# Score-mask seeding in the attention kernel: the opening mask matmul gives way to ScalarE writes into the PSUM accumulators

A Trainium2 kernel in raw Bass, reviewed for correctness before it was run.

## The reference

~~~python
import numpy as np
import jax
import jax.numpy as jnp
def _softmax(x, axis=-1):
    return jax.nn.softmax(x, axis=axis)
def _gelu(x):
    return jax.nn.gelu(x, approximate=True)
def _silu(x):
    return jax.nn.silu(x)
def _sigmoid(x):
    return jax.nn.sigmoid(x)
def _layernorm(x, axis=-1, eps=1e-05):
    m = jnp.mean(x, axis=axis, keepdims=True)
    v = jnp.var(x, axis=axis, keepdims=True)
    return (x - m) / jnp.sqrt(v + eps)
def _scatter_add(tgt, idx, src, axis=0):
    return tgt.at[idx].add(src)
def _segment_sum(src, seg, n):
    return jax.ops.segment_sum(src, seg, n)
kernel_name = 'mk_xattn_seq_d1_seqx_r2_9019f8'
def setup_inputs(seed: int=0):
    np.random.seed(seed)
    _w = jnp.asarray
    def _rec_inputs():
        import jax
        import jax.numpy as jnp
        _rk = jax.random.key(seed)
        x = -0.0003929 + 0.9999 * jax.random.normal(jax.random.fold_in(_rk, 1), (8, 1024, 1024), jnp.float32)
        _lenS = 1024 - jax.random.randint(jax.random.fold_in(_rk, 7), (8,), 0, max(1, 1024 // 4) + 1, jnp.int32)
        _lenS2 = 64 - jax.random.randint(jax.random.fold_in(_rk, 8), (8,), 0, max(1, 64 // 4) + 1, jnp.int32)
        _ctx_2048P = jax.random.normal(jax.random.fold_in(_rk, 11), (8, 16, 1024), jnp.float32)
        _ctx_2048c = jax.random.dirichlet(jax.random.fold_in(_rk, 511), 0.3 * jnp.ones((16,), jnp.float32), (8, 64))
        _ctx_2048t = jnp.einsum('bsk,bkd->bsd', _ctx_2048c, _ctx_2048P)
        _ctx_2048t = _ctx_2048t * jax.lax.rsqrt(jnp.mean(jnp.square(_ctx_2048t)) + 1e-12) * 0.953939
        ctx_2048 = -8.57375e-05 + 0.999917 * (_ctx_2048t + 0.3 * jax.random.normal(jax.random.fold_in(_rk, 611), (8, 64, 1024), jnp.float32))
        _validS = jnp.arange(1024)[None, :] < _lenS[:, None]
        _validS2 = jnp.arange(64)[None, :] < _lenS2[:, None]
        _causal = jnp.tril(jnp.ones((1024, 1024), dtype=bool))
        mask_BxS2_bf1 = jnp.ones((8, 64), dtype=bool)
        return (x, ctx_2048, mask_BxS2_bf1)
    x, ctx_2048, mask_BxS2_bf1 = _rec_inputs()
    def _L0_xattn_setup():
        import jax, jax.numpy as jnp
        import numpy as np
        HIDDEN = 1024
        HEADS = 16
        HEAD_DIM = HIDDEN // HEADS
        LN_EPS = 1e-05
        GATE_INIT = 0.5
        def _layer_norm(x, gamma, beta):
            mu = jnp.mean(x, axis=-1, keepdims=True)
            var = jnp.mean(jnp.square(x - mu), axis=-1, keepdims=True)
            return (x - mu) * jax.lax.rsqrt(var + LN_EPS) * gamma + beta
        key = jax.random.key(seed)
        ks = jax.random.split(key, 8)
        B, T_TEXT, T_AUDIO = (4, 1024, 750)
        s = 0.02
        return {'hidden_states': jax.random.normal(ks[0], (B, T_TEXT, HIDDEN), jnp.float32), 'audio_kv': jax.random.normal(ks[1], (B, T_AUDIO, HIDDEN), jnp.float32), 'audio_attention_mask': jnp.ones((B, T_AUDIO), dtype=bool), 'Wq': jax.random.normal(ks[2], (HIDDEN, HIDDEN), jnp.float32) * s, 'Wk': jax.random.normal(ks[3], (HIDDEN, HIDDEN), jnp.float32) * s, 'Wv': jax.random.normal(ks[4], (HIDDEN, HIDDEN), jnp.float32) * s, 'Wo': jax.random.normal(ks[5], (HIDDEN, HIDDEN), jnp.float32) * s, 'ln_gamma': jnp.ones((HIDDEN,), jnp.float32), 'ln_beta': jnp.zeros((HIDDEN,), jnp.float32), 'gate': jnp.array([GATE_INIT], jnp.float32)}
    _L0_xattn_all = _L0_xattn_setup()
    _L0_xattn_in = {k: v for k, v in _L0_xattn_all.items() if k in ('Wq', 'Wk', 'Wv', 'Wo', 'ln_gamma', 'ln_beta', 'gate')}
    del _L0_xattn_all
    return {'x': x, 'ctx_2048': ctx_2048, 'mask_BxS2_bf1': mask_BxS2_bf1, 'L0_xattn_Wq': _L0_xattn_in['Wq'], 'L0_xattn_Wk': _L0_xattn_in['Wk'], 'L0_xattn_Wv': _L0_xattn_in['Wv'], 'L0_xattn_Wo': _L0_xattn_in['Wo'], 'L0_xattn_ln_gamma': _L0_xattn_in['ln_gamma'], 'L0_xattn_ln_beta': _L0_xattn_in['ln_beta'], 'L0_xattn_gate': _L0_xattn_in['gate']}
def reference(x, ctx_2048, mask_BxS2_bf1, L0_xattn_Wq, L0_xattn_Wk, L0_xattn_Wv, L0_xattn_Wo, L0_xattn_ln_gamma, L0_xattn_ln_beta, L0_xattn_gate):
    import jax
    import jax.numpy as jnp
    def _L0_xattn_ref(hidden_states, audio_kv, audio_attention_mask, Wq, Wk, Wv, Wo, ln_gamma, ln_beta, gate):
        import jax, jax.numpy as jnp
        import numpy as np
        HIDDEN = 1024
        HEADS = 16
        HEAD_DIM = HIDDEN // HEADS
        LN_EPS = 1e-05
        GATE_INIT = 0.5
        def _layer_norm(x, gamma, beta):
            mu = jnp.mean(x, axis=-1, keepdims=True)
            var = jnp.mean(jnp.square(x - mu), axis=-1, keepdims=True)
            return (x - mu) * jax.lax.rsqrt(var + LN_EPS) * gamma + beta
        B, Tt, D = hidden_states.shape
        Ta = audio_kv.shape[1]
        scale = HEAD_DIM ** (-0.5)
        a = _layer_norm(audio_kv, ln_gamma, ln_beta)
        Q = (hidden_states @ Wq.T).reshape(B, Tt, HEADS, HEAD_DIM).transpose(0, 2, 1, 3)
        K = (a @ Wk.T).reshape(B, Ta, HEADS, HEAD_DIM).transpose(0, 2, 1, 3)
        V = (a @ Wv.T).reshape(B, Ta, HEADS, HEAD_DIM).transpose(0, 2, 1, 3)
        scores = jnp.einsum('bhtd,bhsd->bhts', Q, K) * scale
        mask = audio_attention_mask[:, None, None, :]
        scores = jnp.where(mask, scores, jnp.float32(-jnp.inf))
        attn = jax.nn.softmax(scores, axis=-1)
        out = jnp.einsum('bhts,bhsd->bhtd', attn, V)
        out = out.transpose(0, 2, 1, 3).reshape(B, Tt, D)
        out = out @ Wo.T
        return hidden_states + jnp.tanh(gate) * out
    x = _L0_xattn_ref(x, ctx_2048, mask_BxS2_bf1, L0_xattn_Wq, L0_xattn_Wk, L0_xattn_Wv, L0_xattn_Wo, L0_xattn_ln_gamma, L0_xattn_ln_beta, L0_xattn_gate)
    return x
_drawn_inputs = setup_inputs
def setup_inputs(seed=0):
    import zlib
    import numpy as np
    out = dict(_drawn_inputs(seed))
    spreads = {'L0_xattn_ln_gamma': (1.0, 0.6), 'L0_xattn_ln_beta': (0.0, 0.428)}
    factors = {'L0_xattn_Wq': 3.727, 'L0_xattn_Wk': 3.745}
    for name, (base, spread) in spreads.items():
        noise = np.random.default_rng([zlib.crc32(name.encode()), seed]).standard_normal(out[name].shape)
        drawn = base * np.exp(spread * noise) if base else spread * noise
        out[name] = jnp.asarray(drawn.astype(out[name].dtype))
    for name, factor in factors.items():
        out[name] = (out[name] * factor).astype(out[name].dtype)
    return out
~~~

## The kernel before

This version passed the check below.

Parts that the change does not touch are left out, as marked.

~~~python
from contextlib import ExitStack
import concourse.bass as bass
from concourse import mybir
ALU = mybir.AluOpType
ACT = mybir.ActivationFunctionType
AX = mybir.AxisListType
F32 = mybir.dt.float32
F32R = mybir.dt.float32r
U8 = mybir.dt.uint8
P = 128
EPS = 1e-5
HEAD = 64
BIG = 2.0 ** 100
KIB = 1024
def xattn_kernel(nc, x, x_t, ctx_x, mask, wq_b, wk_t, wv_t, wo_t, gamma, beta, gate, out):
    rows, D = x.shape
    B, S = mask.shape
    T = rows // B
    NC = D // P
    CT = B * S // P
    HC = NC // 2
    HD = D // 2
    HT = 512
    assert T == 1024 and D == 1024 and B == 8 and S == 64
    ROUNDS = 2 * B
    STEPS = 14 * ROUNDS
    P1, P5, P6, P3, P7, P2, P4 = range(7)
    QW = 256
    PROBS = 12
    m_scr = nc.dram_tensor("m_scratch", [B, D, D], F32, kind="Internal").ap()
    s_scr = nc.dram_tensor("s_scratch", [rows, D], F32, kind="Internal").ap()
    v_scr = nc.dram_tensor("v_scratch", [2, B * S, D], F32, kind="Internal").ap()
    wo_scr = nc.dram_tensor("wo_split_scratch", [7, P, 2, HC, HD], F32, kind="Internal").ap()
    with ExitStack() as ctx:
        ARENA = 218
        arena = ctx.enter_context(nc.sbuf_tensor("arena", [P, ARENA * KIB], U8))
# ... lines 37 to 39 left out
        def sb(name, shape, dt=F32):
            return ctx.enter_context(nc.sbuf_tensor(name, shape, dt))
        def sem(name):
            return ctx.enter_context(nc.semaphore(name))
        def sems(name, n):
            return [sem(f"{name}{i}") for i in range(n)]
        banks = ctx.enter_context(nc.psum_tensor("banks", [P, 8, 512], F32))
# ... lines 47 to 55 left out
        wo_quarter = at("wo_quarter", 200, [P, 2, 4, QW])
        wo_sum = at("wo_sum", 208, [P, 4, QW])
        wo_ring = at("wo_ring", 212, [P, 3, 2, QW], F32R)
        w_raw = [at("w_raw0", 0, [P, 8, HD]), at("w_raw1", 200, [P, 8, HD])]
        w_ring = at("w_ring", 16, [P, 8, 2, HD], F32R)
        k_half = [at(f"k_half{h}", 48 + 16 * h, [P, 2, HC, B * S], F32R) for h in range(2)]
        v_out = at("v_out", 48, [P, 2, CT, HD], F32R)
        a_parts = at("a_parts", 80, [P, 2, NC, B * S], F32R)
        ctx_n = at("ctx_n", 184, [P, CT, D])
        a_scaled_t = at("a_scaled_t", 152, [P, NC, B * S])
        m_stage = [at("m_stage0", 184, [P, B, HD]), at("m_stage1", 152, [P, B, HD]), at("m_stage2", 168, [P, B, HD])]
        ident = sb("ident", [P, P])
        ones_row = sb("ones_row", [P, P], F32R)
        mask_mov = sb("mask_mov", [P, NC, S], F32R)
        mask_off = nc.sbuf_base - NC * S * 4
        mask_f = nc.alloc_sbuf_tensor_at("mask_f", [P, B, S], F32, offset=mask_off)
        mask_u8 = sb("mask_u8", [P, B, S], U8)
        gamma_s = sb("gamma_s", [P, NC])
        beta_s = sb("beta_s", [P, NC])
        gate_s = sb("gate_s", [P, 1])
        tanh_gate = sb("tanh_gate", [P, 1])
        neg_half = sb("neg_half", [P, 1])
        stats = sb("stats", [P, CT, 2, 6])
        mean_var = sb("mean_var", [P, CT, 2])
        var_eps = sb("var_eps", [P, CT])
        rstd = sb("rstd", [P, CT])
        some_key = sb("some_key", [P, B])
        key_rec = sb("key_rec", [P, B])
        v_scale = sb("v_scale", [P, CT])
        neg_max = sb("neg_max", [P, 2, 8])
        row_sum = sb("row_sum", [P, 2, 8])
        row_rec = sb("row_rec", [P, 2, 8])
        consts_in = sem("consts_in")
        ident_zero = sem("ident_zero")
        ident_made = sem("ident_made")
        rows_zeroed = sem("rows_zeroed")
        mask_step = sem("mask_step")
        gate_ready = sem("gate_ready")
        ctx_in = sems("ctx_in", CT)
        stats_made = sem("stats_made")
        mean_made = sem("mean_made")
        var_added = sem("var_added")
        rstd_made = sem("rstd_made")
        normed = sem("normed")
        a_transposed = sem("a_transposed")
        a_scaled = sem("a_scaled")
        ctx_hi_made = sem("ctx_hi_made")
        ctx_lo_made = sem("ctx_lo_made")
# ... lines 104 to 151 left out
        o_made = sem("o_made")
        def wait(eng, s, value):
            if value > 0:
                eng.wait_ge(s, value)
        others = [("K", 1, c) for c in range(2, NC)] + [("V", half, c) for half in range(2) for c in range(NC)]
        TURNS = [[("K", 0, c)] for c in range(NC)] + [[("K", 1, 0)], [("K", 1, 1)]]
# ... lines 158 to 162 left out
        OPS = [op for turn in TURNS for op in turn]
        ITEMS = len(OPS)
        GROUPS = 2 * NC
        LEAD = 4
# ... lines 167 to 180 left out
        A_QUAD = {P1: (0, 0), P2: (0, 1), P4: (1, 1)}
        A_SUM = {P5: 0, P6: 1, P3: 0, P7: 1}
        A_SUM_NO = {P5: 1, P6: 2, P3: 3, P7: 4}
        TARGET = {P1: 0, P5: 3, P6: 1, P3: 1, P7: 3, P2: 0, P4: 2}
        FIRST_USE = (P1, P5, P6, P4)
        ON_F = (P5, P3, P2)
        B_HOME = {P1: 0, P5: 0, P6: 0, P3: 2, P7: 1, P2: 2, P4: 2}
# ... lines 188 to 217 left out
        REFILL = (8, 8, 9, 10, 11, 11, 12, 12, 13, 14, 16, 16, 17, 18)
# ... lines 219 to 233 left out
        WO_ORDER = (P1, P5, P7, P6, P3, P2, P4)
        WO_PIECES = 7 * 8
# ... lines 236 to 252 left out
        UNITS = 8 * ROUNDS
        MAX, EXP, SUM = 0, 2, 4
# ... lines 255 to 271 left out
        def _(sp):
            def load_weight(w):
                wait(sp, w_lo_made, w - 15)
                sp.dma_start(raw_item(w), weight_item(w)).then_inc(w_in[w % 16], 16)
            def load_wo_quarter(i):
# ... lines 277 to 291 left out
            def load_x(y):
                n, half = y // 2, y % 2
                b, blk = n // 2, n % 2
                src = x_t[b * D + half * HD:b * D + (half + 1) * HD, blk * HT:(blk + 1) * HT]
                sp.dma_start(xq[:, y % 3], src.rearrange("(c p) t -> p c t", p=P)).then_inc(x_in[y % 3], 16)
            def load_b(slot, rnd, half, nh):
                src = m_scr[rnd, half * HD:(half + 1) * HD, nh * HD:(nh + 1) * HD]
                sp.dma_start(b_raw[:, slot], src.rearrange("(c p) n -> p c n", p=P)).then_inc(b_in[slot], 16)
            def store_m(i):
                half, c = i // NC, i % NC
                rows_, cols = slice(c * P, (c + 1) * P), slice(half * HD, (half + 1) * HD)
                sp.wait_ge(m_copied_a, 4 * i + 4)
                sp.wait_ge(m_copied_b, 4 * i + 4)
                first = m_stage[i % 3][:, 0, :]
                if half == 0 and c >= HC:
# ... lines 307 to 322 left out
            sp.dma_start(gate_s[:], gate.partition_broadcast(P)).then_inc(consts_in, 16)
            sp.dma_start(mask_u8[:], mask.partition_broadcast(P)).then_inc(consts_in, 16)
            for w in range(16):
                load_weight(w)
# ... lines 327 to 342 left out
            def load_s(u):
# ... lines 344 to 354 left out
                src = s_scr[base:base + HT, j * P:(j + 1) * P].rearrange("(t i) n -> i t n", i=P)
                sp.dma_start(prob(u).rearrange("p (t n) -> p t n", t=4), src).then_inc(s_in[u % PROBS], 16)
            def load_v(b, g):
                for h in range(2):
                    rr = slice(h * HEAD, (h + 1) * HEAD)
                    for part in range(2):
                        src = v_scr[part, b * S:(b + 1) * S, 2 * g * P:(2 * g + 2) * P].rearrange(
                            "s (g e) -> s g e", g=2)[:, :, rr]
                        sp.dma_start(v_diag[rr, part, 2 * g:2 * g + 2, rr].bitcast(F32), src).then_inc(v_in[g], 16)
            def store_quad(n, q):
                sp.dma_start(quad_rows(s_scr if n < ROUNDS else out, n, q), c_out[:, q]).then_inc(q_stored[q], 16)
# ... lines 366 to 368 left out
            def after_product(n, k):
# ... lines 370 to 372 left out
                if k == P3:
                    sp.wait_ge(added, done + 1 if scores_round else done)
                    store_quad(n, 1)
                if k == P7:
                    sp.wait_ge(added, done + 2 if scores_round else done)
                    store_quad(n, 3)
                    if ROUNDS <= nxt < 2 * ROUNDS:
                        load_quad(nxt, 1)
                if k == P2:
                    sp.wait_ge(added, done + 3 if scores_round else done)
                    store_quad(n, 0)
                    if ROUNDS <= nxt < 2 * ROUNDS:
                        load_quad(nxt, 3)
                if k == P4:
                    if scores_round:
                        sp.wait_ge(copied, 4 * n + 4)
                    else:
                        sp.wait_ge(added, done)
                    store_quad(n, 2)
                if k == P1 and ROUNDS <= n < 2 * ROUNDS:
                    load_quad(n, 2)
            def load_wo_part(k, c):
                if c == 0:
                    sp.wait_ge(item_done, 2 * (14 * (B - 1) + 7 + k + 1))
                if k == 0 and c == 0:
                    for i in range(3):
# ... lines 399 to 458 left out
                    if 2 * (14 * (B - 1) + 8) + 18 * i // 28 == z:
                        load_wo_part(i // 4, i % 4)
            after_product(2 * ROUNDS - 1, P4)
            for s in q_stored:
                sp.wait_ge(s, 16 * 2 * ROUNDS)
        @block.gpsimd
        def _(pool):
            nc.gpsimd.memset(ident[:], 0.0).then_inc(ident_zero, 1)
            pool.wait_ge(ident_zero, 1)
            nc.gpsimd.affine_select(out=ident[:], in_=ident[:], compare_op=ALU.not_equal, fill=1.0, base=0,
                                    pattern=[[-1, P]], channel_multiplier=1).then_inc(ident_made, 1)
            nc.gpsimd.memset(neg_half[:], -0.5).then_inc(ident_zero, 1)
            nc.gpsimd.memset(ones_row[:].bitcast(F32), 0.0).then_inc(rows_zeroed, 1)
            pool.wait_ge(ident_zero, 2)
            for i in range(CT):
                pool.wait_ge(var_added, i + 1)
                nc.gpsimd.tensor_tensor(rstd[:, i:i + 1], var_eps[:, i:i + 1], neg_half[:], ALU.pow
                                        ).then_inc(rstd_made, 1)
            pool.wait_ge(rows_zeroed, 1)
            nc.gpsimd.memset(ones_row[0:1, :].bitcast(F32), 1.0).then_inc(rows_zeroed, 1)
            pool.wait_ge(normed, CT)
            for w in range(ITEMS):
                hi, lo = w_ring[:, w % 8, 0, :], w_ring[:, w % 8, 1, :]
                pool.wait_ge(w_hi_made, w + 1)
                nc.gpsimd.tensor_tensor(lo, raw_item(w), hi.bitcast(F32), ALU.subtract).then_inc(w_lo_made, 1)
            def sum_a(n, k):
                if k == P5:
                    wait_quad(pool, n, 0)
                    wait_quad(pool, n, 1)
                    pool.wait_ge(sum_made, 4 * n)
                    pool.wait_ge(a_lo_made, 7 * (n - 1) + P3 + 1)
                elif k == P6:
                    pool.wait_ge(sum_made, 4 * n + 1)
                    pool.wait_ge(a_lo_made, 7 * (n - 1) + P7 + 1)
                elif k == P3:
                    pool.wait_ge(sum_made, 4 * n + 2)
                    pool.wait_ge(a_lo_made, 7 * n + P5 + 1)
                else:
                    pool.wait_ge(sum_made, 4 * n + 3)
                    pool.wait_ge(a_lo_made, 7 * n + P6 + 1)
                nc.gpsimd.tensor_tensor(a_sum[:, A_SUM[k]], *sum_operands(n, k)).then_inc(sum_made, 1)
            def normalise(u):
                pr = prob(u).rearrange("p (g s) -> p g s", s=S)
                rec = row_rec[:, u % 2, :].unsqueeze(2).to_broadcast([P, 8, S])
                pool.wait_ge(rec_done, u + 1)
                nc.gpsimd.tensor_tensor(pr, pr, rec, ALU.mult).then_inc(probs_done, 1)
            for s in range(90, STEPS):
                n, k = s // 7, s % 7
# ... lines 507 to 510 left out
                if s == 98:
                    pool.wait_ge(b_lo_made, 14 * (B - 1) + 10)
                    nc.gpsimd.memset(v_diag[:].bitcast(F32), 0.0).then_inc(v_zeroed, 1)
                for u in units(soft_slot, 2 * s - SUM):
                    normalise(u)
# ... lines 516 to 521 left out
        def _(act):
            def split_weight_hi(w):
                act.wait_ge(w_in[w % 16], 16 * (w // 16 + 1))
                if w >= 8:
                    wait_item_used(act, w - 8)
                nc.scalar.copy(w_ring[:, w % 8, 0, :], raw_item(w)).then_inc(w_hi_made, 1)
            def split_ctx_hi(c):
                act.wait_ge(a_scaled, c + 1)
                nc.scalar.copy(a_parts[:, 0, c, :], a_scaled_t[:, c, :]).then_inc(ctx_hi_made, 1)
            def copy_k_hi(half):
                for p in range(HC):
# ... lines 533 to 535 left out
            def copy_m(i, p):
                act.wait_ge(m_done, 4 * i + p + 1)
                if p == 0:
                    wait(act, m_stored[i % 3], 32 * (i // 3) - (16 if i == 15 else 0))
                    if i == 15:
                        act.wait_ge(b22_in[0], 16)
# ... lines 542 to 544 left out
            def copy_v_hi(half, i):
                act.wait_ge(v_done, CT * half + i + 1)
                if i == 0 and half == 0:
                    act.wait_ge(mask_step, 7)
                if i == 0 and half == 1:
                    act.wait_ge(v_stored[0], 32)
# ... lines 551 to 572 left out
            def split_a_hi(s):
# ... lines 574 to 576 left out
                else:
                    act.wait_ge(sum_made, 4 * n + A_SUM_NO[k])
                wait(act, item_done, 2 * (s - 1))
                if s == 0:
                    act.wait_ge(m_stored[2], 32 * 4 + 16)
                    act.wait_ge(b22_in[2], 16)
                nc.scalar.copy(a_ring[:, s % 2, 0], a_source(n, k)).then_inc(a_hi_made, 1)
            def split_b_hi(rnd, q):
                k, c = q // 2, 2 * (q % 2)
                if 0 < rnd < B:
                    act.wait_ge(item_done, 2 * (14 * (rnd - 1) + 7 + k + 1))
                elif rnd == 0 and q == 0:
                    act.wait_ge(w_lo_made, 40)
# ... lines 590 to 602 left out
                else:
                    act.wait_ge(t_made, 8 * rnd + 2 * (P5, P6, P7, P4).index(k) + q % 2 + 1)
                nc.scalar.copy(parts[:, k, 0, c:c + 2, :], b_raw[:, B_HOME[k], c:c + 2, :]).then_inc(b_hi_made, 1)
            def round_wo(w):
                if w % 7 == 0:
                    act.wait_ge(wo_quarter_in[w // 7 % 2], 64 * (w // 14 + 1))
                wait(act, wo_summed, wo_sums_by(w))
                wait(act, wo_split_stored[w % 3], 16 * (w // 3))
                nc.scalar.copy(wo_ring[:, w % 3, 0, :], wo_source(w)).then_inc(wo_hi_made, 1)
            def bank_pair(n, k):
                return banks[:, 4:6, :] if k in ON_F else banks[:, 2 * (n % 2):2 * (n % 2) + 2, :]
            def copy_out(n, k):
                if n < ROUNDS and k in FIRST_USE:
                    act.wait_ge(item_done, 2 * (7 * n + k + 1))
                    wait(act, q_stored[TARGET[k]], 16 * n)
                    if n == 0 and k == P1:
                        act.wait_ge(m_stored[0], 32 * 4 + 32)
                        act.wait_ge(b22_in[3], 16)
                    nc.scalar.copy(c_out[:, TARGET[k]], bank_pair(n, k)).then_inc(copied, 1)
            def exponential(u):
                act.wait_ge(max_done, u + 1)
                for g in range(8):
                    cols = slice(g * S, (g + 1) * S)
                    last = nc.scalar.activation(prob(u)[:, cols], prob(u)[:, cols], ACT.Exp,
                                                bias=neg_max[:, u % 2, g:g + 1])
                last.then_inc(exp_done, 1)
            def split_p_hi(u):
                act.wait_ge(p_transposed, u + 1)
                if u == 0:
                    act.wait_ge(t_made, 8 * B)
                wait(act, o_done, u - 1)
                nc.scalar.copy(p_parts[:, u % 2, 0, :], banks[:, 6, :]).then_inc(p_hi_made, 1)
            def copy_o(u):
                m, j = u // 8, u % 8
                y = 2 * (ROUNDS + m) + j // HC
                act.wait_ge(o_done, u + 1)
                if j % HC == 0:
                    wait_pair_free(act, y)
                nc.scalar.copy(xq[:, y % 3, j % HC, :], banks[:, 7, :]).then_inc(o_made, 1)
            for rnd, q in refills(-1):
                split_b_hi(rnd, q)
            split_a_hi(0)
            for i in range(CT):
                copy_v_hi(1, i)
            for s in range(STEPS):
                if s + 1 < STEPS:
                    split_a_hi(s + 1)
                if s > 0:
                    copy_out((s - 1) // 7, (s - 1) % 7)
                for rnd, q in refills(s):
                    split_b_hi(rnd, q)
                for w in wo_pieces(s):
                    round_wo(w)
                for z in (2 * s, 2 * s + 1):
                    for u in units(split_slot, z):
                        split_p_hi(u)
                    for u in units(evac_slot, z):
                        copy_o(u)
                    for u in units(soft_slot, z - EXP):
                        exponential(u)
        @block.vector
        def _(dve):
            def normalise_context(i):
                dve.wait_ge(rstd_made, i + 1)
                nc.vector.tensor_scalar(ctx_n[:, i, :], ctx_n[:, i, :], mean_var[:, i, 0:1], rstd[:, i:i + 1],
                                        ALU.subtract, ALU.mult).then_inc(normed, 1)
            for i in range(CT):
                dve.wait_ge(ctx_in[i], 16)
                for h in range(2):
                    nc.vector.bn_stats(stats[:, i, h, :], ctx_n[:, i, h * 512:(h + 1) * 512]).then_inc(stats_made, 1)
                dve.wait_ge(stats_made, 2 * i + 2)
                nc.vector.bn_aggr(mean_var[:, i, :], stats[:, i, :, :]).then_inc(mean_made, 1)
                dve.wait_ge(mean_made, i + 1)
                nc.vector.tensor_scalar(var_eps[:, i:i + 1], mean_var[:, i, 1:2], EPS, None, ALU.add
# ... lines 677 to 680 left out
            def scale_context(c):
                dve.wait_ge(a_transposed, c + 1)
                nc.vector.tensor_scalar(a_scaled_t[:, c, :], banks[:, c, :], gamma_s[:, c:c + 1], beta_s[:, c:c + 1],
                                        ALU.mult, ALU.add).then_inc(a_scaled, 1)
            def split_ctx_lo(c):
                dve.wait_ge(ctx_hi_made, c + 1)
# ... lines 687 to 693 left out
            for c in range(HC, NC):
                split_ctx_lo(c)
            nc.vector.tensor_scalar(mask_f[:], mask_u8[:], -1.0, BIG, ALU.add, ALU.mult).then_inc(mask_step, 1)
            dve.wait_ge(mask_step, 1)
            nc.vector.tensor_reduce(some_key[:], mask_f[:], AX.X, ALU.max).then_inc(mask_step, 1)
            dve.wait_ge(mask_step, 2)
            nc.vector.tensor_scalar(some_key[:], some_key[:], BIG, 1.0 / BIG, ALU.add, ALU.mult).then_inc(mask_step, 1)
            dve.wait_ge(mask_step, 3)
            nc.vector.reciprocal(key_rec[:], some_key[:]).then_inc(mask_step, 1)
            dve.wait_ge(mask_step, 4)
            nc.vector.tensor_tensor(key_rec[:], key_rec[:], some_key[:], ALU.mult).then_inc(mask_step, 1)
            dve.wait_ge(mask_step, 5)
            dve.wait_ge(gate_ready, 1)
            by_parity = key_rec[:].rearrange("p (i h) -> p i h", h=2)
            for h in range(2):
                rr = slice(h * S, (h + 1) * S)
                nc.vector.tensor_scalar(v_scale[rr, :], by_parity[rr, :, h], tanh_gate[rr, 0:1], None, ALU.mult
                                        ).then_inc(mask_step, 1)
            def split_k_lo(half):
                for p in range(HC):
                    dve.wait_ge(k_hi_made, HC * half + p + 1)
                    nc.vector.scalar_tensor_tensor(out=k_half[half][:, 1, p, :], in0=banks[:, HC * half + p, :],
                                                   scalar=HEAD ** -0.5, in1=k_half[half][:, 0, p, :].bitcast(F32),
                                                   op0=ALU.mult, op1=ALU.subtract).then_inc(k_lo_made, 1)
            def copy_m(i, p):
                dve.wait_ge(m_done, 4 * i + p + 1)
                if p == 0:
                    wait(dve, m_stored[i % 3], 32 * (i // 3) - (16 if i == 15 else 0))
                    if i == 15:
                        dve.wait_ge(b22_in[0], 16)
                to = m_stage[i % 3][:, :, (2 * p + 1) * S:(2 * p + 2) * S]
                nc.vector.tensor_copy(to, banks[:, 2 * (p % 2) + 1, :].rearrange("p (b s) -> p b s", s=S)
                                      ).then_inc(m_copied_b, 1)
            def split_v_lo(half, i):
                dve.wait_ge(v_hi_made, CT * half + i + 1)
                nc.vector.scalar_tensor_tensor(out=v_out[:, 1, i, :], in0=banks[:, 4 + i, :],
                                               scalar=v_scale[:, i:i + 1], in1=v_out[:, 0, i, :].bitcast(F32),
                                               op0=ALU.mult, op1=ALU.subtract).then_inc(v_lo_made, 1)
            for t in range(ITEMS):
                kind, half, c = OPS[t]
                if kind == "M":
                    for p in range(4):
                        copy_m(NC * half + c, p)
                elif c == NC - 1 and kind == "K":
                    split_k_lo(half)
                elif c == NC - 1 and half == 0:
                    for i in range(CT):
                        split_v_lo(0, i)
            def make_mask(rnd):
                wait(dve, item_done, 2 * (14 * (rnd - 1) + 8))
                src = mask_u8[0:1, rnd:rnd + 1, :].to_broadcast([1, NC, S])
                nc.vector.tensor_scalar(mask_mov[0:1], src, -1.0, BIG, ALU.add, ALU.mult).then_inc(mask_made, 1)
            def split_a_lo(s):
                n, k = s // 7, s % 7
                dve.wait_ge(a_hi_made, s + 1)
                nc.vector.tensor_tensor(a_ring[:, s % 2, 1], a_source(n, k), a_ring[:, s % 2, 0].bitcast(F32),
                                        ALU.subtract).then_inc(a_lo_made, 1)
            def split_b_lo(rnd, q):
                k, c = q // 2, 2 * (q % 2)
                dve.wait_ge(b_hi_made, 14 * rnd + q + 1)
                nc.vector.tensor_tensor(parts[:, k, 1, c:c + 2, :], b_raw[:, B_HOME[k], c:c + 2, :],
                                        parts[:, k, 0, c:c + 2, :].bitcast(F32), ALU.subtract).then_inc(b_lo_made, 1)
            def sum_b(rnd, k, h):
                r0, r1, r2 = (b_raw[:, i, 2 * h:2 * h + 2, :] for i in range(3))
                if k == P5:
                    wait_b(dve, rnd, 1)
                    dve.wait_ge(b_lo_made, 14 * rnd + h + 1)
                    to, one, two = r0, r1, r0
                elif k == P6:
                    wait_b(dve, rnd, 2)
                    dve.wait_ge(b_lo_made, 14 * rnd + 2 + h + 1)
                    to, one, two = r0, r2, r0
                elif k == P7:
                    dve.wait_ge(t_made, 8 * rnd + h + 1)
                    to, one, two = r1, r2, r1
                else:
                    dve.wait_ge(t_made, 8 * rnd + 2 + h + 1)
                    dve.wait_ge(b_lo_made, 14 * rnd + 10 + h + 1)
                    to, one, two = r2, r2, r0
                nc.vector.tensor_tensor(to, one, two, ALU.subtract).then_inc(t_made, 1)
            def sum_wo(w):
                k = WO_ORDER[w % 7]
                b11, b12, b21, b22 = wo_quads(w)
                t1, t3, t2, t4 = (wo_sum[:, i, :] for i in range(4))
                dve.wait_ge(wo_quarter_in[w // 7 % 2], 64 * (w // 14 + 1))
                wait(dve, wo_lo_made, w - 6)
                if k == P5:
                    to, one, two = t1, b12, b11
# ... lines 782 to 786 left out
                else:
                    dve.wait_ge(wo_summed, 4 * (w // 7) + 3)
                    to, one, two = t4, b21, t2
                nc.vector.tensor_tensor(to, one, two, ALU.subtract).then_inc(wo_summed, 1)
            def split_wo_lo(w):
                dve.wait_ge(wo_hi_made, w + 1)
                nc.vector.tensor_tensor(wo_ring[:, w % 3, 1, :], wo_source(w), wo_ring[:, w % 3, 0, :].bitcast(F32),
                                        ALU.subtract).then_inc(wo_lo_made, 1)
            def sum_a(n, k):
# ... lines 796 to 807 left out
                else:
                    dve.wait_ge(sum_made, 4 * n + 3)
                    dve.wait_ge(a_lo_made, 7 * n + P6 + 1)
                nc.vector.tensor_tensor(a_sum[:, A_SUM[k]], *sum_operands(n, k)).then_inc(sum_made, 1)
            def refill(s):
                for rnd, q in refills(s):
# ... lines 814 to 818 left out
            def add_out(n, k):
                q = TARGET[k]
                if n < ROUNDS and k in FIRST_USE:
                    return
                dve.wait_ge(item_done, 2 * (7 * n + k + 1))
                if n >= ROUNDS:
                    if k in FIRST_USE:
                        dve.wait_ge(q_in[q], 16 * (n - ROUNDS + 1))
                    dve.wait_ge(added, 3 * ROUNDS + 7 * (n - ROUNDS) + k)
                else:
                    dve.wait_ge(copied, 4 * n + {P3: 3, P7: 2, P2: 1}[k])
                nc.vector.tensor_tensor(c_out[:, q], bank_pair(n, k), c_out[:, q], ALU.add).then_inc(added, 1)
            def row_max(u):
                dve.wait_ge(s_in[u % PROBS], 16 * (u // PROBS + 1))
                wait(dve, exp_done, u - 1)
                nc.vector.tensor_reduce(neg_max[:, u % 2, :], prob(u).rearrange("p (g s) -> p g s", s=S),
                                        AX.X, ALU.max, negate=True).then_inc(max_done, 1)
            def sum_rows(u):
                dve.wait_ge(exp_done, u + 1)
                nc.vector.reduce_sum(row_sum[:, u % 2, :], prob(u).rearrange("p (g s) -> p g s", s=S),
                                     AX.X).then_inc(sum_done, 1)
                dve.wait_ge(sum_done, u + 1)
                wait(dve, probs_done, u - 1)
                nc.vector.reciprocal(row_rec[:, u % 2, :], row_sum[:, u % 2, :]).then_inc(rec_done, 1)
            def split_p_lo(u):
                dve.wait_ge(p_hi_made, u + 1)
                nc.vector.tensor_tensor(p_parts[:, u % 2, 1, :], banks[:, 6, :], p_parts[:, u % 2, 0, :].bitcast(F32),
                                        ALU.subtract).then_inc(p_lo_made, 1)
            nc.vector.memset(mask_mov[:].bitcast(F32), 0.0).then_inc(rows_zeroed, 1)
            dve.wait_ge(rows_zeroed, 3)
            make_mask(0)
            refill(-1)
            split_a_lo(0)
            sum_a(0, P5)
            for i in range(CT):
                split_v_lo(1, i)
            for s in range(STEPS):
                n, k = s // 7, s % 7
                if s > 0 and n >= ROUNDS:
                    add_out((s - 1) // 7, (s - 1) % 7)
                if s + 1 < STEPS:
                    split_a_lo(s + 1)
                if n < ROUNDS:
                    if k == P1:
                        sum_a(n, P6)
                    if k == P5:
# ... lines 865 to 872 left out
                for w in wo_pieces(s):
                    split_wo_lo(w)
                for w in wo_pieces(s + 1):
                    if WO_ORDER[w % 7] in (P5, P7, P6, P4):
                        sum_wo(w)
                for z in (2 * s, 2 * s + 1):
                    for u in units(soft_slot, z - SUM):
                        sum_rows(u)
                    for u in units(soft_slot, z - MAX):
                        row_max(u)
                    for u in units(split_slot, z):
                        split_p_lo(u)
                if s % 14 == 9 and s // 14 + 1 < B:
                    make_mask(s // 14 + 1)
            add_out(2 * ROUNDS - 1, P4)
        @block.tensor
        def _(pe):
            pe.wait_ge(ident_made, 1)
            for i in range(CT):
                pe.wait_ge(normed, i + 1)
                for c in range(NC):
                    t = pe.transpose(banks[:, c, i * P:(i + 1) * P], ctx_n[:, i, c * P:(c + 1) * P], ident[:])
                    if i == CT - 1:
                        t.then_inc(a_transposed, 1)
            def three(to, w_parts, m_parts, first, last, joined=False):
                (wh, wl), (mh, ml) = w_parts, m_parts
                pe.matmul(to, wl, mh, start=first, stop=False, skip_group_check=joined)
                pe.matmul(to, wh, ml, start=False, stop=False, skip_group_check=joined)
                return pe.matmul(to, wh, mh, start=False, stop=last, skip_group_check=joined)
            def k_tile(w, p):
                _, half, c = OPS[w]
# ... lines 904 to 914 left out
            def m_pair(w, p):
# ... lines 916 to 919 left out
                if pair >= 2:
                    pe.wait_ge(m_copied_a, pair - 1)
                    pe.wait_ge(m_copied_b, pair - 1)
                for t_w, t_k in ((1, 0), (0, 1), (0, 0)):
                    for h in range(2):
# ... lines 925 to 956 left out
            def transpose_p(u):
                pe.wait_ge(probs_done, u + 1)
                wait(pe, p_lo_made, u)
                for t in range(4):
                    cols = slice(t * P, (t + 1) * P)
                    m = pe.transpose(banks[:, 6, cols], prob(u)[:, cols], ident[:])
                m.then_inc(p_transposed, 1)
            def values(u):
                m, j = u // 8, u % 8
                pe.wait_ge(p_lo_made, u + 1)
                wait(pe, o_made, u)
                if j % 2 == 0 and m % 2 == 0:
                    pe.wait_ge(v_in[j // 2], 64 * (m // 2 + 1))
                three(banks[:, 7, :], [v_diag[:, t, j, :] for t in range(2)], [p_parts[:, u % 2, t, :] for t in range(2)],
                      True, True).then_inc(o_done, 1)
            def item(s, g):
                n, k = s // 7, s % 7
                rnd = s // 14
                if g == 0:
                    pe.wait_ge(a_lo_made, s + 1)
                    if n % 2 == 0 and rnd < B:
                        pe.wait_ge(b_lo_made, 14 * rnd + 2 * k + 2)
                    if n == ROUNDS:
                        pe.wait_ge(wo_part_in[k], 64)
                    if s == 0:
                        pe.wait_ge(m_copied_a, 4 * GROUPS)
                        pe.wait_ge(m_copied_b, 4 * GROUPS)
                    if s == 1:
                        pe.wait_ge(v_lo_made, 2 * CT)
                    if k == P1 and n < ROUNDS:
                        pe.wait_ge(mask_made, rnd + 1)
                    if n < ROUNDS:
                        if k == P6:
                            pe.wait_ge(copied, 4 * n + 1)
                        if k == P3:
                            pe.wait_ge(copied, 4 * n + 2)
                        if k == P7:
                            pe.wait_ge(copied, 4 * n + 3)
                        if k == P2:
                            pe.wait_ge(added, 3 * n + 1)
                        if k == P4:
                            pe.wait_ge(added, 3 * n + 2)
                        if k == P5:
                            wait(pe, added, 3 * n)
                        if k == P1 and n > 1:
                            pe.wait_ge(copied, 4 * (n - 1))
                    else:
                        before = 3 * ROUNDS + 7 * (n - ROUNDS)
                        if k >= 2:
                            pe.wait_ge(added, before + k - 1)
                        elif k == P5:
                            pe.wait_ge(added, before - 1 if n > ROUNDS else before)
                        else:
                            pe.wait_ge(copied, 4 * ROUNDS if n == ROUNDS + 1 else 4 * (ROUNDS - 1))
                            if n > ROUNDS + 1:
                                pe.wait_ge(added, before - 7)
                to = banks[:, 4 + g, :] if k in ON_F else banks[:, 2 * (n % 2) + g, :]
                opens = k in ON_F[::2] or k == P1
                if k == P1 and n < ROUNDS:
                    pe.matmul(to, ones_row[:], mask_mov[:].rearrange("p h s -> p (h s)"), start=True, stop=False,
                              skip_group_check=True)
                    opens = False
                for c in range(HC):
                    last = three(to, [a_ring[:, s % 2, t, c, g, :] for t in range(2)],
                                 [parts[:, k, t, c, :] for t in range(2)], opens and c == 0, c == HC - 1, True)
                    if c == HC - 1:
                        last.then_inc(item_done, 1)
                    for u in units(values_at, 4 * (2 * s + g) + c):
                        values(u)
                    for u in units(turn_at, 4 * (2 * s + g) + c):
                        transpose_p(u)
            for z in range(2 * STEPS):
                item(z // 2, z % 2)
def kernel(x, ctx_2048, mask_BxS2_bf1, L0_xattn_Wq, L0_xattn_Wk, L0_xattn_Wv, L0_xattn_Wo,
# ... lines 1031 to 1053 left out
    args = [nc.dram_tensor(name, a.shape, mybir.dt.from_np(a.dtype), kind="ExternalInput").ap()
            for name, a in arrays.items()]
    out = nc.dram_tensor("out", (b * t, d), F32, kind="ExternalOutput").ap()
# ... lines 1057 to 1060 left out
~~~

## The change

The score rounds used to open each P1 product with an extra matmul of `ones_row` and `mask_mov`, which put the key mask into the accumulator. This version keeps `mask_f` for the whole kernel and lets ScalarE copy it, broadcast over heads, into the two PSUM banks of a round before P1 starts (`put_mask`). P1 then accumulates onto it with `start=False`. That removes 32 matmuls, the per-batch `make_mask` on VectorE and two SBUF constants. The masks of rounds 0 and 1 are written once the setup products leave banks 0–3, and each later mask is written one round ahead.

~~~diff
--- before.py
+++ after.py
@@ -64,12 +64,9 @@
         ctx_n = at("ctx_n", 184, [P, CT, D])
         a_scaled_t = at("a_scaled_t", 152, [P, NC, B * S])
         m_stage = [at("m_stage0", 184, [P, B, HD]), at("m_stage1", 152, [P, B, HD]), at("m_stage2", 168, [P, B, HD])]
         ident = sb("ident", [P, P])
-        ones_row = sb("ones_row", [P, P], F32R)
-        mask_mov = sb("mask_mov", [P, NC, S], F32R)
-        mask_off = nc.sbuf_base - NC * S * 4
-        mask_f = nc.alloc_sbuf_tensor_at("mask_f", [P, B, S], F32, offset=mask_off)
+        mask_f = sb("mask_f", [P, B, S])
         mask_u8 = sb("mask_u8", [P, B, S], U8)
         gamma_s = sb("gamma_s", [P, NC])
         beta_s = sb("beta_s", [P, NC])
         gate_s = sb("gate_s", [P, 1])
@@ -87,9 +84,8 @@
         row_rec = sb("row_rec", [P, 2, 8])
         consts_in = sem("consts_in")
         ident_zero = sem("ident_zero")
         ident_made = sem("ident_made")
-        rows_zeroed = sem("rows_zeroed")
         mask_step = sem("mask_step")
         gate_ready = sem("gate_ready")
         ctx_in = sems("ctx_in", CT)
         stats_made = sem("stats_made")
@@ -467,16 +463,13 @@
             pool.wait_ge(ident_zero, 1)
             nc.gpsimd.affine_select(out=ident[:], in_=ident[:], compare_op=ALU.not_equal, fill=1.0, base=0,
                                     pattern=[[-1, P]], channel_multiplier=1).then_inc(ident_made, 1)
             nc.gpsimd.memset(neg_half[:], -0.5).then_inc(ident_zero, 1)
-            nc.gpsimd.memset(ones_row[:].bitcast(F32), 0.0).then_inc(rows_zeroed, 1)
             pool.wait_ge(ident_zero, 2)
             for i in range(CT):
                 pool.wait_ge(var_added, i + 1)
                 nc.gpsimd.tensor_tensor(rstd[:, i:i + 1], var_eps[:, i:i + 1], neg_half[:], ALU.pow
                                         ).then_inc(rstd_made, 1)
-            pool.wait_ge(rows_zeroed, 1)
-            nc.gpsimd.memset(ones_row[0:1, :].bitcast(F32), 1.0).then_inc(rows_zeroed, 1)
             pool.wait_ge(normed, CT)
             for w in range(ITEMS):
                 hi, lo = w_ring[:, w % 8, 0, :], w_ring[:, w % 8, 1, :]
                 pool.wait_ge(w_hi_made, w + 1)
@@ -618,8 +611,18 @@
                     if n == 0 and k == P1:
                         act.wait_ge(m_stored[0], 32 * 4 + 32)
                         act.wait_ge(b22_in[3], 16)
                     nc.scalar.copy(c_out[:, TARGET[k]], bank_pair(n, k)).then_inc(copied, 1)
+            def put_mask(n):
+                if n < 2:
+                    act.wait_ge(mask_step, 1)
+                    act.wait_ge(m_copied_b, 4 * GROUPS)
+                else:
+                    act.wait_ge(copied, 4 * (n - 1))
+                    act.wait_ge(added, 3 * (n - 1))
+                src = mask_f[:, n // 2:n // 2 + 1, :].to_broadcast([P, 2 * NC, S])
+                to = banks[:, 2 * (n % 2):2 * (n % 2) + 2, :].rearrange("p g (h s) -> p (g h) s", s=S)
+                nc.scalar.copy(to, src).then_inc(mask_made, 1)
             def exponential(u):
                 act.wait_ge(max_done, u + 1)
                 for g in range(8):
                     cols = slice(g * S, (g + 1) * S)
@@ -638,8 +641,10 @@
                 act.wait_ge(o_done, u + 1)
                 if j % HC == 0:
                     wait_pair_free(act, y)
                 nc.scalar.copy(xq[:, y % 3, j % HC, :], banks[:, 7, :]).then_inc(o_made, 1)
+            for n in range(2):
+                put_mask(n)
             for rnd, q in refills(-1):
                 split_b_hi(rnd, q)
             split_a_hi(0)
             for i in range(CT):
@@ -648,8 +653,10 @@
                 if s + 1 < STEPS:
                     split_a_hi(s + 1)
                 if s > 0:
                     copy_out((s - 1) // 7, (s - 1) % 7)
+                if s % 7 == 1 and s > 7 and s // 7 + 1 < ROUNDS:
+                    put_mask(s // 7 + 1)
                 for rnd, q in refills(s):
                     split_b_hi(rnd, q)
                 for w in wo_pieces(s):
                     round_wo(w)
@@ -738,12 +745,8 @@
                     split_k_lo(half)
                 elif c == NC - 1 and half == 0:
                     for i in range(CT):
                         split_v_lo(0, i)
-            def make_mask(rnd):
-                wait(dve, item_done, 2 * (14 * (rnd - 1) + 8))
-                src = mask_u8[0:1, rnd:rnd + 1, :].to_broadcast([1, NC, S])
-                nc.vector.tensor_scalar(mask_mov[0:1], src, -1.0, BIG, ALU.add, ALU.mult).then_inc(mask_made, 1)
             def split_a_lo(s):
                 n, k = s // 7, s % 7
                 dve.wait_ge(a_hi_made, s + 1)
                 nc.vector.tensor_tensor(a_ring[:, s % 2, 1], a_source(n, k), a_ring[:, s % 2, 0].bitcast(F32),
@@ -843,11 +846,8 @@
             def split_p_lo(u):
                 dve.wait_ge(p_hi_made, u + 1)
                 nc.vector.tensor_tensor(p_parts[:, u % 2, 1, :], banks[:, 6, :], p_parts[:, u % 2, 0, :].bitcast(F32),
                                         ALU.subtract).then_inc(p_lo_made, 1)
-            nc.vector.memset(mask_mov[:].bitcast(F32), 0.0).then_inc(rows_zeroed, 1)
-            dve.wait_ge(rows_zeroed, 3)
-            make_mask(0)
             refill(-1)
             split_a_lo(0)
             sum_a(0, P5)
             for i in range(CT):
@@ -881,10 +881,8 @@
                     for u in units(soft_slot, z - MAX):
                         row_max(u)
                     for u in units(split_slot, z):
                         split_p_lo(u)
-                if s % 14 == 9 and s // 14 + 1 < B:
-                    make_mask(s // 14 + 1)
             add_out(2 * ROUNDS - 1, P4)
         @block.tensor
         def _(pe):
             pe.wait_ge(ident_made, 1)
@@ -983,9 +981,9 @@
                         pe.wait_ge(m_copied_b, 4 * GROUPS)
                     if s == 1:
                         pe.wait_ge(v_lo_made, 2 * CT)
                     if k == P1 and n < ROUNDS:
-                        pe.wait_ge(mask_made, rnd + 1)
+                        pe.wait_ge(mask_made, n + 1)
                     if n < ROUNDS:
                         if k == P6:
                             pe.wait_ge(copied, 4 * n + 1)
                         if k == P3:
@@ -1010,13 +1008,9 @@
                             pe.wait_ge(copied, 4 * ROUNDS if n == ROUNDS + 1 else 4 * (ROUNDS - 1))
                             if n > ROUNDS + 1:
                                 pe.wait_ge(added, before - 7)
                 to = banks[:, 4 + g, :] if k in ON_F else banks[:, 2 * (n % 2) + g, :]
-                opens = k in ON_F[::2] or k == P1
-                if k == P1 and n < ROUNDS:
-                    pe.matmul(to, ones_row[:], mask_mov[:].rearrange("p h s -> p (h s)"), start=True, stop=False,
-                              skip_group_check=True)
-                    opens = False
+                opens = k in ON_F[::2] or (k == P1 and n >= ROUNDS)
                 for c in range(HC):
                     last = three(to, [a_ring[:, s % 2, t, c, g, :] for t in range(2)],
                                  [parts[:, k, t, c, :] for t in range(2)], opens and c == 0, c == HC - 1, True)
                     if c == HC - 1:
~~~

## The check

The check is the build for the chip, then a run in the instruction-level simulator with its race detector on. The run must end, and the outputs must be finite and agree with the reference within bounds. The ways it can end:

A. it passes
B. a data race: two accesses to the same memory (SBUF, PSUM or DRAM) that nothing orders, a PSUM bank conflict among them
C. a semaphore race: a wait that different increments can meet, or an increment or clear that is not ordered with a wait and can change what the wait sees
D. deadlock or hang: instructions wait on each other for ever, whether the build finds the cycle, the simulator stops, or the run times out
E. NaN or inf turns up in an output or on the way
F. wrong values: finite, but they differ from the reference by more than the check allows
G. a read of memory that was never written or still holds another tile's data, or an access out of bounds
H. the build refuses the kernel: no space, an operand or instruction that the hardware rules do not allow, or a check of the builder such as low-precision accumulation
I. the chip stops the program with an error

## The review, before the run

**Seed and written-bits.** P1 of a score round now has `opens` false, so it adds only where the bits are set. The Trainium skill's PSUM page says ScalarE writes do not change these bits. The M products last wrote banks 0–3, all 512 columns on 128 partitions, judging by the `p (b s) -> p b s` copies. No later score product on banks 0–3 uses `start=True`, so the bits stay set. The input mask is all ones, so `mask_f` is 0 and either bit state gives the same sum. P1 feeds quadrants 0, 1, 3 and 2 once each, as before. Value rounds still open through `k == P1 and n >= ROUNDS`. Safe.

**Counts.** `mask_made` gets two increments up front. It then gets one at each s = 8, 15, …, 99, for n = 2..15, giving 16 in all. PE waits `n + 1`. All increments come from ScalarE in order. Safe.

**Rounds n ≥ 2.** The pair `2 * (n % 2)` was last used by round n-2.
- Its ScalarE readers (P1, P6, P4) are covered by `act.wait_ge(copied, 4 * (n - 1))`.
- Its VectorE reader (P7) is covered by `added >= 3 * (n - 1)`.
- PE's P4 write precedes that round's last copy.
- While the mask is written, PE works on the other pair and banks 4 and 5.

For n = 2 the waits are 4 and 3, exactly round 0's totals. No bank conflict.

**Deadlock.** At s = 7m+1, ScalarE has already issued `split_a_hi(7m+2)` and `copy_out(m, P1)`. The adds of round m-1 need nothing that ScalarE issues later. PE itself waits `added >= 3 * n` at P5. At the start, `m_copied_b >= 64` needs only PE, SP, GpSimd and VectorE work whose ScalarE inputs are already issued. No cycle found.

**SBUF, shapes and dtype.** `ones_row` (512 B) is gone, and the 2 KiB that `mask_mov` shared with `mask_f` is now `mask_f` alone. `mask_f` is never overwritten and is guarded by `mask_step >= 1`. Source and destination are both [128, 16, 64]; g and h merge because 8 × 64 = 512. The output is fp32, a 4-byte dtype, as ScalarE's PSUM writes require. No visible use of the removed names remains.

**Rounds 0 and 1, the least trusted place.** These wait only `act.wait_ge(mask_step, 1)` and `act.wait_ge(m_copied_b, 4 * GROUPS)`. `m_copied_b` counts VectorE's copies, which read banks 1 and 3. Banks 0 and 2 are read by ScalarE's own `copy_m`, counted by `m_copied_a`, and nothing here waits for that.

- The indirect chain is `m_copied_b` 64 ← `m_done` 64 ← PE's pair 63, which waited `m_copied_a >= pair - 1` = 62. That covers ScalarE copies 0–61.
- Copy 62 reads bank 0, and `put_mask(0)` then writes banks 0 and 1. Copy 63 reads bank 2, and `put_mask(1)` then writes banks 2 and 3.
- Only issue order on ScalarE stands between these reads and writes. No semaphore does.

PE's own start at `s == 0` waits for both counters, but that is a different engine and comes later.

Elsewhere the kernel does wait on an engine's own semaphore for write-after-read:
- `sum_b` P7 waits `t_made` before overwriting r1, which its P5 sum read.
- `sum_b` P5 waits `b_lo_made` before overwriting r0.
- `sum_wo` waits `wo_lo_made, w - 6`.
- `put_mask` for n ≥ 2 waits ScalarE's own `copied`.

No visible place in the passing version relies on bare program order for such a pair. That suggests the detector asks for a semaphore on one engine too. If it accepts program order for a read followed by a write, the version passes. Adding `act.wait_ge(m_copied_a, 4 * GROUPS)` would close the gap.

A: 0.42, B: 0.46, C: 0.02, D: 0.02, E: 0.01, F: 0.03, G: 0.01, H: 0.02, I: 0.01

Forecast: B

## The result

The version failed with a data race.

~~~text
RaceCondition: Single-core race (core 0)
WRITE(banks) without proper synchronization with prior op READ(banks) which is Activation instruction #131, but this WRITE is only synchronized with Activation instructions through #130.
Prior Instruction I-2332 : ACT TensorCopy wait:S[m_done]>=63 out=[dt.float32@m_stage0_71_set+256:[[4096, 128], [512, 8], [1, 64]]] in=[dt.float32@banks_set:[[4096, 128], [1, 512]]]  update:S[m_copied_a]++1
Current Instruction I-2340 : ACT TensorCopy wait:S[m_copied_b]>=64 out=[dt.float32@banks_set:[[4096, 128], [1, 1024]]] in=[dt.float32@mask_f_set:[[512, 128], [0, 16], [1, 64]]]  update:S[mask_made]++1
~~~

## The repair

A later version passed the same check. Against the failing version:

~~~diff
--- before.py
+++ after.py
@@ -609,18 +609,19 @@
                     act.wait_ge(item_done, 2 * (7 * n + k + 1))
                     wait(act, q_stored[TARGET[k]], 16 * n)
                     if n == 0 and k == P1:
                         act.wait_ge(m_stored[0], 32 * 4 + 32)
                         act.wait_ge(b22_in[3], 16)
                     nc.scalar.copy(c_out[:, TARGET[k]], bank_pair(n, k)).then_inc(copied, 1)
             def put_mask(n):
                 if n < 2:
                     act.wait_ge(mask_step, 1)
+                    act.wait_ge(m_copied_a, 4 * GROUPS)
                     act.wait_ge(m_copied_b, 4 * GROUPS)
                 else:
                     act.wait_ge(copied, 4 * (n - 1))
                     act.wait_ge(added, 3 * (n - 1))
                 src = mask_f[:, n // 2:n // 2 + 1, :].to_broadcast([P, 2 * NC, S])
                 to = banks[:, 2 * (n % 2):2 * (n % 2) + 2, :].rearrange("p g (h s) -> p (g h) s", s=S)
                 nc.scalar.copy(to, src).then_inc(mask_made, 1)
             def exponential(u):
                 act.wait_ge(max_done, u + 1)
~~~

## Why

**The fault.** `put_mask` for rounds 0 and 1 overwrites banks that ScalarE's own last M copies have just read, and of the M copies it waits only for VectorE's:

`act.wait_ge(mask_step, 1)`
`act.wait_ge(m_copied_b, 4 * GROUPS)`

ScalarE counts its own copies on `m_copied_a`. The new code never waits for that counter.

**Which instructions collide.** The prior instruction waits `S[m_done]>=63`. `copy_m` waits `4 * i + p + 1`, so 63 means i = 15, p = 2, which is copy 62 counting from 0. The tool shows it reading 512 columns from the start of `banks`, that is bank 0. It increments `m_copied_a` from 62 to 63.

The current instruction writes 1024 columns from the start of `banks`, that is banks 0 and 1, with `mask_f_set` as its source. That is `put_mask(0)`.

**Why the order is one short.** `m_copied_b >= 64` does carry some order back to ScalarE.
- VectorE's 64th copy waits `m_done >= 64`.
- PE's last pair, 63, had waited `pe.wait_ge(m_copied_a, pair - 1)`, which is 62.
- Sixty-two increments cover copies 0 to 61.

Copy 62 is the first one outside this chain. That agrees with the message: the read is Activation #131, and the write "is only synchronized with Activation instructions through #130". The count makes #130 copy 61, if no other ScalarE instruction stands between the two.

By the same count, copy 63 is uncovered as well. It reads bank 2, and `put_mask(1)` writes banks 2 and 3. The tool stopped at the first pair, so that second conflict is not run.

Program order on ScalarE does place copy 62 before `put_mask(0)`. The detector did not accept that as order for this read and the write that follows it.

**The repair.** The whole diff is one line:

`act.wait_ge(m_copied_a, 4 * GROUPS)`

`GROUPS` is `2 * NC` = 16, so the wait asks for 64. All 64 ScalarE copies must then have completed, copies 62 and 63 included, before either mask is written. The wait cannot block for ever, because every increment comes from a copy that ScalarE issued earlier. It adds a real completion dependency at the place that lacked one, so it cures the fault rather than hiding it.

VectorE's readers of banks 1 and 3 stay covered by the `m_copied_b` line, which the repair leaves alone. The branch for `n >= 2` is also unchanged. It already waited on ScalarE's own `copied` together with VectorE's `added`, and the passing run found nothing wrong there.

PE's waits for both counters at `s == 0` have no bearing on this race. They hold back PE's products, not ScalarE's mask write.

**Not settled.** The input mask is all ones, so every seed is 0. The passing run does not show that a non-zero seed from ScalarE is added correctly. The failing run stopped before any output was compared.

## On a chip

Nothing shown settles whether a chip would go wrong: the Trainium skill's VectorE page measures stale data for a same-engine read after a write with no semaphore, but not for a ScalarE write after a read. With the copies issued in their numbered order (ScalarE's calls of `copy_m` are not printed), at least one ScalarE instruction and the `m_copied_b` wait stand between each read and its overwrite. If a write did overtake the read, mask values would land in part of the last M block.

## The review in hindsight

The review was right. The step that decided it was following `m_copied_b` 64 back through `m_done` and PE's `pair - 1` to `m_copied_a >= 62`, and concluding "That covers ScalarE copies 0–61." It then named copy 62's read of bank 0 against `put_mask(0)`, which is the pair that the tool reported, and proposed the line that the repair added.

The remaining question was whether the detector accepts program order on one engine. The review answered it from the kernel's own habits: `sum_b`, `sum_wo` and the `n >= 2` branch all wait on the engine's own semaphore before overwriting what it had read. That evidence pointed one way, so leaving 0.42 on a pass was more hedging than the argument supported.

## What to carry to other kernels

When an engine gains a write to a buffer that it also read, look for a wait on that engine's own completion counter. In this run the race detector did not take program order on one engine as enough, even for a read followed by a write. Where two engines share the reading, wait for both counters (for the writing engine's own reads an explicit drain serves too), unless a draining barrier of both engines stands between, or the wait on one already covers the other engine's reads through a chain of waits. A chain through a third engine may stop short by its double-buffering slack, here `pair - 1`, so work out the last covered instruction with numbers.
